# A change to a kernel

A Trainium2 kernel in raw Bass. Each change is traced through the code before it is run; then its result is given, and at the end why.

## The inputs

The reference program's inputs, by name, type and shape:

~~~text
L0_attn_x: float32 [2, 1024, 512]
L0_attn_Wq: float32 [512, 512]
L0_attn_bq: float32 [512]
L0_attn_Wk: float32 [512, 512]
L0_attn_bk: float32 [512]
L0_attn_Wv: float32 [512, 512]
L0_attn_bv: float32 [512]
L0_attn_Wg: float32 [512, 512]
L0_attn_bg: float32 [512]
L0_attn_Wo: float32 [512, 512]
L0_attn_bo: float32 [512]
L0_ffn_Wr: float32 [512, 32]
L0_ffn_Wg: float32 [32, 512, 352]
L0_ffn_Wu: float32 [32, 512, 352]
L0_ffn_Wd: float32 [32, 352, 512]
L0_ffn_Wsg: float32 [512, 1408]
L0_ffn_Wsu: float32 [512, 1408]
L0_ffn_Wsd: float32 [1408, 512]
L0_ffn_Wse: float32 [512, 1]
L0_c: float32 [2, 512]
L0_wmod: float32 [512, 3072]
~~~

## The kernel

This version passes the check below. Parts that the changes do not touch are left out, as marked.

~~~python
import concourse.bass as bass
from concourse import mybir
from contextlib import ExitStack
F32 = mybir.dt.float32
F32R = mybir.dt.float32r
BF16 = mybir.dt.bfloat16
F16 = mybir.dt.float16
I32 = mybir.dt.int32
U32 = mybir.dt.uint32
ALU = mybir.AluOpType
ACT = mybir.ActivationFunctionType
P = 128
B, T, D = 2, 1024, 512
H, DK = 16, 32
CS = 64
KC = D // P
TPB = T // P
NT = B * TPB
HG = P // DK
# ... lines 20 to 23 left out
E, TOPK, CAP = 32, 4, 64
RW = E + 2
F, FS = 352, 1408
def raw(ap):
    return ap.bitcast(F32)
# ... lines 29 to 67 left out
class SharedFFN:
    def __init__(self, nc, io, scr, area, rows, psum, sem):
        self.nc, self.weights = nc, io["ws"]
# ... lines 71 to 73 left out
        self.hT = cut(GROUP * cols, SUB * 2 * D).rearrange("p (i s c t) -> p i s c t", i=SUB, s=2, c=KC)
        used = GROUP * cols + SUB * 2 * D
        self.guT = [cut(used + c * 2 * D, 2 * D).rearrange("p (s t) -> p s t", s=2) for c in range(GROUP)]
        self.ws_raw, self.gu = rows[:, 0:3 * D], rows[:, 3 * D:4 * D]
# ... lines 78 to 84 left out
    def load_gu(self, sp, n):
        if n:
            sp.wait_ge(self.wgu_lo, n)
        sp.dma_start(self.ws_raw[:, self.gu_w], self.weights[n][:, self.gu_w]).then_inc(self.wgu_in, 16)
    def load_down(self, sp, n):
        if n:
            sp.wait_ge(self.wdn_lo, n)
        sp.dma_start(self.ws_raw[:, self.down_w], self.weights[n][:, self.down_w]).then_inc(self.wdn_in, 16)
    def load_tokens(self, sp, s):
        sp.dma_start(raw(self.hT.rearrange("p i s c t -> p i (s c t)")), self.h2T[:, bass.ds(s * SUB, SUB), :])\
# ... lines 95 to 101 left out
    def gu_low(self, dve, n, c):
        dve.wait_ge(self.wgu_hi, n + 1)
        self.nc.vector.tensor_tensor(self.ws[c][:, 1, self.gu_w], self.ws_raw[:, self.gu_w],
                                     raw(self.ws[c][:, 0, self.gu_w]), ALU.subtract).then_inc(self.wgu_lo, 1)
    def down_low(self, dve, n, c):
        dve.wait_ge(self.wdn_hi, n + 1)
        self.nc.vector.tensor_tensor(self.ws[c][:, 1, self.down_w], self.ws_raw[:, self.down_w],
                                     raw(self.ws[c][:, 0, self.down_w]), ALU.subtract).then_inc(self.wdn_lo, 1)
    def multiply(self, which, r):
        w = lambda c: slice(which * D + c * P, which * D + (c + 1) * P)
        product(self.nc, self.pair[r][which],
                [((self.ws[r][:, 0, w(c)], self.ws[r][:, 1, w(c)]), (self.hT[:, :, 0, c, :], self.hT[:, :, 1, c, :]))
                 for c in range(KC)]).then_inc(self.gate_mm if which == 0 else self.up_mm, 1)
def attention(nc, io, scr):
    with ExitStack() as ctx:
        def sb(name, shape, dt=F32):
            return ctx.enter_context(nc.sbuf_tensor(name, shape, dt))
        def sem(name):
            return ctx.enter_context(nc.semaphore(name))
# ... lines 121 to 145 left out
        rows = io["rows"]
        xin = [rows[:, i * D:(i + 1) * D] for i in range(2)]
        xhat = sb("xhat", [P, D])
        h_buf = [rows[:, (2 + i) * D:(3 + i) * D] for i in range(2)]
        hT = [sb(f"hT{i}", [P, 2, KC, P], F32R) for i in range(2)]
# ... lines 151 to 172 left out
        waited_pool, waited_dve, waited_sp = (io[f"waited_{e}"] for e in ("pool", "dve", "sp"))
# ... lines 174 to 213 left out
        uses = {n: sum(slot[x] == slot[n] for x in jobs[:i + 1]) for i, n in enumerate(jobs)}
# ... lines 215 to 226 left out
        with nc.Block() as block:
            @block.sync
            def _(sp):
# ... lines 230 to 255 left out
                def step(j, b):
# ... lines 257 to 260 left out
                    if real(j, b, 3):
                        jl, bl = lag(j, b, 3)
                        wait_tile(sp, x2_done, j, b, 3)
                        sp.sem_inc(waited_sp, 1)
# ... lines 265 to 271 left out
                    if real(j, b, 3):
                        jl, bl = lag(j, b, 3)
                        wait_tile(sp, h2T_lo, j, b, 3)
                        sp.dma_start(scr["h2T"][bl, jl], raw(h2T[:]).rearrange("p s c t -> p (s c t)"))\
# ... lines 276 to 295 left out
            def _(pool):
# ... lines 297 to 310 left out
                def sine(j, b, n):
                    wait_tile(pool, (q_out if n == "q" else k_out), j, b)
                    wait_tile(pool, rope_done[n], j, b, 1)
                    pool.sem_inc(waited_pool, 1)
# ... lines 315 to 318 left out
                def step(j, b):
# ... lines 320 to 330 left out
                    if real(j, b, -2):
                        jn, bn = lag(j, b, -2)
                        wait_tile(pool, mv1_done, j, b, -2)
                        pool.sem_inc(waited_pool, 1)
# ... lines 335 to 349 left out
                    if real(j, b, 2):
                        jl, bl = lag(j, b, 2)
                        wait_tile(pool, mv2_done, j, b, 2)
                        pool.sem_inc(waited_pool, 1)
# ... lines 354 to 369 left out
            def _(act):
# ... lines 371 to 388 left out
                def step(j, b):
# ... lines 390 to 408 left out
                    if real(j, b, -1):
# ... lines 410 to 412 left out
                        nc.scalar.copy(hT[bn][:, 0], bank[0][:].rearrange("p (c t) -> p c t", c=KC)).then_inc(hT_hi, 1)
# ... lines 414 to 423 left out
            def _(dve):
# ... lines 425 to 429 left out
                def prepare(part):
# ... lines 431 to 437 left out
                    for n in parts[part]:
                        if n in MODS:
                            modulation(n)
                        else:
                            dve.wait_ge(hi_done, split_no[n] + 1)
                            nc.vector.tensor_tensor(w_lo[n][:], stage[slot[n]].rearrange("p (c n) -> p c n", c=KC),
                                                    raw(w_hi[n][:]), ALU.subtract).then_inc(lo_done, 1)
                    if part == 0:
                        dve.wait_ge(csilu_act, 2)
                        nc.vector.tensor_tensor(wr_lo[:], proj[:, 0:KC * RW].rearrange("p (c n) -> p c n", c=KC),
                                                raw(wr_hi[:]), ALU.subtract).then_inc(csilu_ready, 1)
                        dve.wait_ge(csilu_ready, 2)
                        dve.wait_ge(const_ready, 6)
                    dve.wait_ge(mod_ready, 4 * sum(n in MODS for x in parts[:part + 1] for n in x))
                def modulation(n):
# ... lines 453 to 467 left out
                    for bb in range(B):
                        for top_half in range(2):
                            rows = slice(64 * top_half, 64 * top_half + 64)
                            target = x2[bb][rows, :] if n == "gb" else dst[n][rows, bb, :]
# ... lines 472 to 506 left out
                def step(j, b):
# ... lines 508 to 515 left out
                    if real(j, b, 3):
                        jl, bl = lag(j, b, 3)
                        wait_tile(dve, h2T_hi, j, b, 3)
                        nc.vector.tensor_tensor(h2T[:, 1], bank[2][:].rearrange("p (c t) -> p c t", c=KC),
                                                raw(h2T[:, 0]), ALU.subtract).then_inc(h2T_lo, 1)
# ... lines 521 to 532 left out
                    if real(j, b, 2):
                        wait_tile(dve, oT_hi, j, b, 2)
                        nc.vector.tensor_tensor(oT[:, 1], bank[3][:].rearrange("p (c t) -> p c t", c=KC),
                                                raw(oT[:, 0]), ALU.subtract).then_inc(oT_lo, 1)
# ... lines 537 to 540 left out
                    if real(j, b, -2):
# ... lines 542 to 545 left out
                        dve.sem_inc(waited_dve, 1)
# ... lines 547 to 553 left out
                    if real(j, b, -2):
# ... lines 555 to 557 left out
                        nc.vector.tensor_scalar(xhat[:], xin[bn], mv1[bn][:, 0:1], rs1[bn][:, 1:2],
                                                ALU.subtract, ALU.mult).then_inc(xhat_done, 1)
                    if real(j, b, 0):
                        rotated(j, b, "q")
                    if real(j, b, 2):
# ... lines 563 to 577 left out
                        dve.sem_inc(waited_dve, 1)
# ... lines 579 to 581 left out
                    if real(j, b, -1):
                        jn, bn = lag(j, b, -1)
                        wait_tile(dve, hT_hi, j, b, -1)
                        nc.vector.tensor_tensor(hT[bn][:, 1], bank[0][:].rearrange("p (c t) -> p c t", c=KC),
                                                raw(hT[bn][:, 0]), ALU.subtract).then_inc(hT_lo, 1)
                    if real(j, b, 2):
                        jl, bl = lag(j, b, 2)
                        wait_tile(dve, rs2_done, j, b, 2)
                        nc.vector.tensor_scalar(xhat2[:], x2[bl][:], mv2[bl][:, 0:1], rs2[bl][:, 1:2],
                                                ALU.subtract, ALU.mult).then_inc(xhat2_done, 1)
# ... lines 592 to 623 left out
            def _(pe):
# ... lines 625 to 652 left out
                def chunk_state(j, b, c):
# ... lines 654 to 659 left out
                    rows = slice(c * CS, (c + 1) * CS)
                    for g in range(NG):
                        last = nc.tensor.matmul(psS[:, g // 2, (g % 2) * SW:(g % 2 + 1) * SW],
                                                feat[bl][rows, D + g * P:D + (g + 1) * P],
                                                v_buf[bl][rows, g, :], start=True, stop=True)
                    last.then_inc(s_mm, 1)
                def step(j, b):
                    if real(j, b, 0):
                        wait_tile(pe, hT_lo, j, b)
                        project("k", bank[0][:], hT[b]).then_inc(k_mm, 1)
# ... lines 670 to 676 left out
                    if real(j, b, 0):
                        wait_tile(pe, g_out, j, b, 1)
                        project("v", bank[1][:], hT[b]).then_inc(v_mm, 1)
# ... lines 680 to 692 left out
                    if real(j, b, 0):
                        wait_tile(pe, k_out, j, b)
                        project("q", bank[0][:], hT[b]).then_inc(q_mm, 1)
# ... lines 696 to 714 left out
                    if real(j, b, 0):
                        wait_tile(pe, v_out, j, b)
                        project("g", bank[1][:], hT[b]).then_inc(g_mm, 1)
# ... lines 718 to 725 left out
                                last = nc.tensor.matmul(psN[c * CS:(c + 1) * CS, g // 2, (g % 2) * SW:(g % 2 + 1) * SW],
                                                        qT[:, g, c * CS:(c + 1) * CS], blocks[c][:, g, :],
                                                        start=True, stop=True)
                        last.then_inc(n_mm, 1)
                def begin_ffn(part):
                    if part == 1:
                        pe.wait_ge(shared.wgu_lo, 1)
                        pe.wait_ge(shared.hT_in, 16)
                        pe.wait_ge(q_out, NT)
                        shared.multiply(0, 0)
                        pe.wait_ge(g_out, NT)
                        shared.multiply(1, 0)
                run_steps(pe, step, prepare, begin_ffn)
FCH = FS // P
GROUP = 3
NGROUPS = -(-FCH // GROUP)
SUB = 4
UNITS = NT // SUB
XPU = 4
FIRST_X = 2
LAST_X = FIRST_X + E // XPU
TABLE_COLS = 8 + E + 2 * NT + P
FX = -(-F // P)
RAW_SLOTS = 4
S1 = CAP // 8
def chunks_of(g):
    return GROUP if g < NGROUPS - 1 else FCH - GROUP * (NGROUPS - 1)
def chunk_no(u, c, last):
    if last:
        return GROUP * UNITS * (NGROUPS - 1) + chunks_of(NGROUPS - 1) * (u - UNITS * (NGROUPS - 1)) + c
    return GROUP * u + c
def per_engine(order):
    fine = []
    for what, r in order:
        fine += [("mult", r), ("gu_lo", r)] if what == "up" else [(what, r)]
    return {"pe": order, "act": order, "pool": order, "dve": fine, "sp": [("hT", 0)]}
ROUTING0 = {
    "pe": [("gate", 1), ("up", 1), ("gate", 2), ("up", 2), ("down", 0),
           ("route", "positions"), ("down", 1), ("down", 2), ("down", 3)],
    "act": [("gate", 0), ("up", 0), ("first_gu", 2), ("route", "exp"), ("first_down", 1), ("gate", 1), ("up", 1),
            ("first_down", 2), ("gate", 2), ("up", 2)],
    "dve": [("mult", 0), ("gu_lo", 0), ("first_gu", 2), ("route", "softmax"), ("first_down", 1), ("mult", 1),
            ("gu_lo", 1), ("first_down", 2), ("mult", 2), ("gu_lo", 2), ("route", "one_hot"), ("route", "picks"), ("down", 0), ("down", 1), ("down", 2),
            ("down", 3), ("route", "digits")],
    "pool": [],
    "sp": [("hT", 0)],
}
ROUTING1 = {
    "pe": [("gate", 0), ("up", 0), ("gate", 1), ("up", 1), ("route", "tokens"), ("gate", 2), ("up", 2), ("down", 0),
           ("down", 1), ("down", 2), ("down", 3)],
    "act": [("gate", 0), ("up", 0), ("gate", 1), ("up", 1), ("gate", 2), ("up", 2),
            ("split_g", 4), ("split_u", 4)],
    "dve": [("route", "high"), ("mult", 0), ("gu_lo", 0), ("route", "low"), ("mult", 1), ("gu_lo", 1), ("route", "slots"),
            ("mult", 2), ("gu_lo", 2), ("down", 0), ("down", 1), ("down", 2), ("down", 3), ("split_g", 4),
            ("split_u", 4)],
    "pool": [("gather", 0), ("gather", 1)],
    "sp": [("route", "out"), ("first_x", 0), ("route", "columns"), ("first_x", 1), ("first_x", 2), ("hT", 0)],
}
WITH_X = {
    "pe": [("rows", 0), ("gate", 0), ("gu", 0), ("up", 0), ("mid", 0), ("gate", 1), ("exp_down", 0), ("gu", 1),
           ("up", 1), ("mid", 1), ("gate", 2), ("rows", 1), ("exp_down", 1), ("gu", 2), ("up", 2), ("mid", 2),
           ("exp_down", 2), ("down", 0), ("gu", 3), ("down", 1), ("down", 2), ("mid", 3), ("down", 3), ("exp_down", 3)],
    "act": [("rows", 0), ("split_d", 0), ("gate", 0), ("low", 0), ("silu", 0), ("split_g", 1), ("split_u", 1), ("up", 0), ("mid", 0),
            ("gate", 1), ("exp_down", 0), ("split_d", 1), ("low", 1), ("silu", 1), ("split_g", 2), ("split_u", 2),
            ("up", 1), ("mid", 1), ("gate", 2), ("rows", 1), ("exp_down", 1), ("split_d", 2), ("low", 2),
            ("silu", 2), ("split_g", 3), ("mid", 2), ("up", 2), ("split_u", 3), ("exp_down", 2), ("split_d", 3),
            ("low", 3), ("silu", 3), ("split_g", 4), ("split_u", 4), ("mid", 3), ("exp_down", 3)],
    "dve": [("rows", 0), ("split_d", 0), ("sum", 0), ("xmul", 0), ("mult", 0), ("split_g", 1), ("mid", 0), ("split_u", 1), ("gu_lo", 0),
            ("exp_down", 0), ("split_d", 1), ("sum", 1), ("xmul", 1), ("mult", 1), ("split_g", 2), ("mid", 1),
            ("split_u", 2), ("gu_lo", 1), ("rows", 1), ("exp_down", 1), ("split_d", 2), ("sum", 2), ("xmul", 2),
            ("mult", 2), ("mid", 2), ("gu_lo", 2), ("split_g", 3), ("split_u", 3), ("exp_down", 2), ("down", 0),
            ("split_d", 3), ("sum", 3), ("xmul", 3), ("down", 1), ("split_g", 4), ("down", 2), ("mid", 3),
            ("split_u", 4), ("down", 3), ("exp_down", 3)],
    "pool": [("ye_out", 0), ("ye_out", 1), ("gather", 0), ("gather", 1), ("ye_out", 2), ("ye_out", 3)],
    "sp": [("weights", 1), ("weights", 2), ("weights", 3), ("hT", 0), ("weights", 4)],
}
COMBINE4 = {
    "pe": [("gate", 0), ("up", 0), ("gate", 1), ("up", 1), ("gate", 2), ("up", 2), ("down", 0), ("down", 1),
           ("down", 2), ("down", 3)],
    "act": [("gate", 0), ("up", 0), ("gate", 1), ("up", 1), ("gate", 2), ("up", 2)],
    "dve": [("mult", 0), ("gu_lo", 0), ("combine", 0), ("mult", 1), ("gu_lo", 1), ("combine", 1), ("mult", 2),
            ("gu_lo", 2), ("combine", 2), ("down", 0), ("down", 1), ("down", 2), ("down", 3), ("combine", 3)],
    "pool": [("fetch", 2), ("fetch", 3), ("fetch", 4), ("fetch", 5)],
    "sp": [("hT", 0)],
}
COMBINE2 = {
    "pe": [("gate", 0), ("up", 0), ("gate", 1), ("up", 1), ("down", 0), ("down", 1), ("down", 2), ("down", 3)],
    "act": [("gate", 0), ("up", 0), ("gate", 1), ("up", 1)],
    "dve": [("mult", 0), ("gu_lo", 0), ("combine", 0), ("mult", 1), ("gu_lo", 1), ("combine", 1), ("down", 0),
            ("down", 1), ("down", 2), ("down", 3), ("times_gb", 0), ("times_gb", 1), ("times_gb", 2), ("times_gb", 3)],
    "pool": [("fetch", 2), ("fetch", 3), ("add_x2", 0), ("add_x2", 1), ("add_x2", 2), ("add_x2", 3)],
    "sp": [("x2", 0), ("hT", 0)],
}
LAST = {
    **COMBINE2,
    "dve": COMBINE2["dve"][:6] + [(what, r) for r in range(SUB) for what in ("down", "times_gb", "add_x2")],
    "pool": [],
    "sp": [("store", 1), ("x2", 0), ("last", 0), ("last", 1), ("last", 2), ("last", 3)],
}
def last_experts(order):
    return {e: [x for x in items if x[0] != "gather" and x[1] != 4] for e, items in order.items()}
def insert(items, at, after):
    out = []
    for x in items:
        new = at.get(x, [])
        out += [x] + new if after else new + [x]
    return out
def free_time(act):
    return "mid" if ("mid", 0) in act else "up"
def with_next_group(order, chunks):
    gu = [("new_gu", c) for c in range(chunks)]
    sp = order["sp"]
    if ("weights", 1) in sp:
        sp = insert(sp, {("weights", c + 1): [gu[c]] for c in range(chunks)}, False)
    else:
        sp = gu + sp
    return {**order, "act": insert(order["act"], {(free_time(order["act"]), c): [gu[c]] for c in range(chunks)}, True),
            "dve": insert(order["dve"], {("gu_lo", c): [gu[c]] for c in range(chunks)}, True),
            "sp": insert(sp, {("hT", 0): [("next_down", 0)]}, True)}
def with_new_down(order, chunks):
    new = [("new_down", c) for c in range(chunks)]
    later = lambda name: {(name, c - 1): [new[c]] for c in range(1, chunks)}
    sp = order["sp"]
    sp = insert(sp, {("weights", c): [new[c]] for c in range(1, chunks)}, True) \
        if ("weights", 1) in sp else new[1:] + sp
    return {**order, "act": insert(insert(order["act"], {("up", 0): [new[0]]}, False), later(free_time(order["act"])), True),
            "dve": insert(insert(order["dve"], {("mult", 0): [new[0]]}, False), later("gu_lo"), True), "sp": sp}
def run_units(eng, name, unit):
    def run(g, s, kind, order):
        unit(g, s, kind, order[name])
    run(0, 0, "routing0", ROUTING0)
    run(0, 1, "routing1", ROUTING1)
    run(0, 2, "experts", WITH_X)
    run(0, 3, "experts", with_next_group(WITH_X, chunks_of(1)))
    run(1, 0, "experts", with_new_down(WITH_X, chunks_of(1)))
    with eng.Fori(1, 3) as s:
        run(1, s, "experts", WITH_X)
    run(1, 3, "experts", with_next_group(WITH_X, chunks_of(2)))
    run(2, 0, "experts", with_new_down(WITH_X, chunks_of(2)))
    run(2, 1, "experts", last_experts(WITH_X))
# ... lines 866 to 871 left out
def ffn(nc, io, scr, out):
    with ExitStack() as ctx:
        def sb(name, shape, dt=F32):
            return ctx.enter_context(nc.sbuf_tensor(name, shape, dt))
        def sem(name):
            return ctx.enter_context(nc.semaphore(name))
# ... lines 878 to 884 left out
        gu, guT = shared.gu, shared.guT
        sig4 = sb("sig4", [P, SUB])
        wx_raw = sb("wx_raw", [P, RAW_SLOTS, FX * D])
        wx = [sb(f"wx_{n}", [P, 2, FX * D], F32R) for n in ("gate", "up", "down")]
        rows = [sb(f"token_rows{i}", [P, D]) for i in range(2)]
# ... lines 890 to 903 left out
        free = wx_raw[:].rearrange("p s n -> p (s n)")
# ... lines 905 to 913 left out
        one_hot = one_hot_flat.rearrange("p (t k e) -> p t k e", k=TOPK, e=E)
# ... lines 915 to 919 left out
        before = take(P // 2).bitcast(BF16)
# ... lines 921 to 923 left out
        pos_i, c0 = by_tile(rows[0][:].bitcast(I32)), by_tile(rows[1][:])
# ... lines 925 to 941 left out
        gu_hi, gu_lo = sem("gu_hi"), sem("gu_lo")
        dn_mm, dn_evac, sig4_done = sem("dn_mm"), sem("dn_evac"), sem("sig4_done")
        wx_in = [sem(f"wx_in{i}") for i in range(RAW_SLOTS)]
        wxg_hi, wxd_hi = sem("wxg_hi"), sem("wxd_hi")
        wxg_lo, wxd_lo = sem("wxg_lo"), sem("wxd_lo")
        tok_copied, rows_in = sem("tok_copied"), [sem(f"rows_in{i}") for i in range(2)]
        rows_mm, rows_hi, rows_lo = sem("rows_mm"), sem("rows_hi"), sem("rows_lo")
        xgu_mm, xlow, xsum, xadd = sem("xgu_mm"), sem("xlow"), sem("xsum"), sem("xadd")
        xsil, xgu_done = sem("xsil"), sem("xgu_done")
        mid_mm, mid_hi, mid_lo = sem("mid_mm"), sem("mid_hi"), sem("mid_lo")
        xd_mm, y_low, ye_add, ye_out = sem("xd_mm"), sem("y_low"), sem("ye_add"), sem("ye_out")
# ... lines 953 to 957 left out
        waited_pool, waited_pe = io["waited_pool"], io["waited_pe"]
# ... lines 959 to 964 left out
        def raw_value(m, x):
            per_unit = 64
            return per_unit * x + sum(32 if k % 3 == 2 else 16 for k in range(m % RAW_SLOTS, m + 1, RAW_SLOTS))
# ... lines 968 to 971 left out
        with nc.Block() as block:
            @block.sync
            def _(sp):
# ... lines 975 to 977 left out
                def load_matrix(x, m):
                    e, slot = x * XPU + m // 3, m % RAW_SLOTS
                    old_e, old = x * XPU + (m - RAW_SLOTS) // 3, (m - RAW_SLOTS) % 3
                    if not (isinstance(old_e, int) and old_e < 0):
                        if old == 2:
                            sp.wait_ge(wxd_lo, 2 + old_e + 1)
                        else:
                            sp.wait_ge(wxg_lo, 2 + 2 * old_e + old + 1)
                    if m % 3 < 2:
                        w = io["wg_x"] if m % 3 == 0 else io["wu_x"]
                        sp.dma_start(wx_raw[:, slot, 0:KC * F], w[e].rearrange("(p c) f -> p (c f)", c=KC))\
                          .then_inc(wx_in[slot], 16)
                    else:
                        w, full = io["wd_x"][e], F // P
                        sp.dma_start(wx_raw[:, slot, 0:full * D].rearrange("p (c n) -> p c n", n=D),
                                     w[0:full * P].rearrange("(c p) n -> p c n", p=P)).then_inc(wx_in[slot], 16)
                        sp.dma_start(wx_raw[0:F - full * P, slot, full * D:FX * D], w[full * P:F])\
                          .then_inc(wx_in[slot], 16)
                def unit(g, s, kind, order):
                    u = UNITS * g + s
                    x = u - FIRST_X
                    for what, r in order:
                        if (what, r) == ("route", "out"):
# ... lines 1001 to 1003 left out
                        elif what == "route":
# ... lines 1005 to 1008 left out
                        elif what == "first_x":
                            sp.wait_ge(r_pe, 2)
                            load_matrix(x, 3 * XPU + r)
                        elif what == "weights":
                            for m in range(3 * r, 3 * r + 3):
                                load_matrix(x, m)
                        elif what == "hT":
                            sp.wait_ge(up_mm, chunk_no(u, chunks_of(g), g == NGROUPS - 1))
                            nxt = (s + 1) % UNITS if isinstance(s, int) else s + 1
                            shared.load_tokens(sp, nxt)
                        elif what == "new_gu":
                            shared.load_gu(sp, GROUP * (g + 1) + r)
                        elif what == "next_down":
                            shared.load_down(sp, GROUP * (g + 1))
                        elif what == "new_down":
                            shared.load_down(sp, GROUP * g + r)
                        elif what == "x2":
                            if not (isinstance(s, int) and s == 0):
                                sp.wait_ge(x2_add, SUB * s)
                            else:
                                sp.wait_ge(wxg_lo, 2 + 2 * E)
                                sp.wait_ge(wxd_lo, 2 + E)
                            sp.dma_start(x2u, x2_tiles[:, bass.ds(s * SUB, SUB), :]).then_inc(x2u_in, 16)
                        elif what == "store":
                            sp.wait_ge(x2_add, SUB * s)
                            sp.dma_start(out_tiles[:, bass.ds((s - r) * SUB, SUB), :],
                                         acc[:, bass.ds((s - r) * SUB, SUB), :]).then_inc(out_done, 16)
                        elif what == "last":
                            i = s * SUB + r
                            sp.wait_ge(last_add, r + 1)
                            sp.dma_start(out_tiles[:, i:i + 1, :], acc[:, i:i + 1, :]).then_inc(out_done, 16)
                run_units(sp, "sp", unit)
                sp.wait_ge(out_done, 16 * (UNITS - 1 + SUB))
            @block.gpsimd
            def _(pool):
                pool.memset(xgu[:, F:FX * P], 0.0).then_inc(r_consts, 1)
                pool.memset(ones, 1.0).then_inc(r_consts, 1)
                def unit(g, s, kind, order):
                    u = UNITS * g + s
                    for what, r in order:
                        if what == "gather":
                            x = u - FIRST_X + 1
                            if r == 0:
                                pool.wait_ge(rows_mm, 1 + 2 * x)
                                pool.wait_ge(tok_moved, 32)
                                pool.tensor_copy(tok_now[:], tok_of_slot[:, bass.ds(x * 2, 2)]).then_inc(tok_copied, 1)
                                pool.wait_ge(tok_copied, x + 1)
                                pool.sem_inc(waited_pool, 1)
                            pool.indirect_dma_start(rows[r][:], None, h2_rows,
                                                    bass.IndirectOffsetOnAxis(tok_now[:, r:r + 1], 0))\
                                .then_inc(rows_in[r], 16)
                        elif what == "ye_out":
                            e = (u - FIRST_X) * XPU + r
                            pool.wait_ge(ye_add, 1 + e + 1)
                            pool.sem_inc(waited_pool, 1)
                            pool.dma_start(scr["ye"][e], ye[:]).then_inc(ye_out, 16)
                        elif what == "add_x2":
                            i = s * SUB + r
                            pool.wait_ge(x2u_in, 16 * (s + 1))
                            pool.wait_ge(gb_mul, i + 1)
                            pool.tensor_tensor(acc[:, i], acc[:, i], x2u[:, r], ALU.add).then_inc(x2_add, 1)
                        elif what == "fetch":
                            i = tile_no(kind, s, r)
                            if r == 0:
                                pool.wait_ge(wxg_lo, 2 + 2 * E)
                                pool.wait_ge(wxd_lo, 2 + E)
                            if not (isinstance(i, int) and i < 2):
                                pool.wait_ge(cm_step, TOPK * (i - 1))
                            pool.tensor_copy(slot_now[r % 2][:], slot_top[:, i, :]).then_inc(slot_copied, 1)
                            pool.wait_ge(ye_out, 16 * E)
                            pool.wait_ge(slot_copied, i + 1)
                            pool.sem_inc(waited_pool, 1)
                            for k in range(TOPK):
                                pool.indirect_dma_start(y_buf[r % 2][k], None, ye_rows,
                                                        bass.IndirectOffsetOnAxis(slot_now[r % 2][:, k:k + 1], 0))\
                                    .then_inc(y_in[r % 2][k], 16)
                run_units(pool, "pool", unit)
            @block.scalar
            def _(act):
                def unit(g, s, kind, order):
                    u, x = UNITS * g + s, UNITS * g + s - FIRST_X
                    e0 = x * XPU
                    for what, r in order:
                        if isinstance(r, int):
                            q, e = chunk_no(u, r, g == NGROUPS - 1), e0 + r
                        if what == "gate":
# ... lines 1095 to 1098 left out
                        elif what == "up":
# ... lines 1100 to 1102 left out
                            nc.scalar.copy(guT[r][:, 0], gu).then_inc(gu_hi, 1)
                        elif what == "first_gu":
                            shared.gu_high(act, r, r)
                        elif what == "first_down":
# ... lines 1107 to 1113 left out
                        elif what == "route" and r == "exp":
# ... lines 1115 to 1117 left out
                        elif what in ("split_g", "split_u"):
                            i = 0 if what == "split_g" else 1
                            slot = (3 * r + i) % RAW_SLOTS
                            act.wait_ge(xgu_mm, 1 + e)
                            act.wait_ge(wx_in[slot], raw_value(3 * r + i, x))
                            nc.scalar.copy(wx[i][:, 0, 0:KC * F], wx_raw[:, slot, 0:KC * F]).then_inc(wxg_hi, 1)
                        elif what == "split_d":
                            act.wait_ge(xd_mm, 1 + e)
                            slot = (3 * r + 2) % RAW_SLOTS
                            act.wait_ge(wx_in[slot], raw_value(3 * r + 2, x))
                            nc.scalar.copy(wx[2][:, 0], wx_raw[:, slot]).then_inc(wxd_hi, 1)
                        elif what == "rows":
                            act.wait_ge(rows_mm, 1 + 2 * x + r + 1)
                            act.wait_ge(xgu_mm, 1 + e0)
                            nc.scalar.copy(xs[r][:].rearrange("p h c m -> p c h m")[:, :, :, 0:CAP],
                                           psT[:].rearrange("p (c h m) -> p c h m", c=KC, h=2)).then_inc(rows_hi, 1)
                        elif what == "low":
                            act.wait_ge(xgu_mm, 1 + e + 1)
                            act.wait_ge(xadd, 1 + e)
                            nc.scalar.copy(low_g[:], psXG[CAP:P, 0:F]).then_inc(xlow, 1)
                            nc.scalar.copy(low_u[:], psXU[CAP:P, 0:F]).then_inc(xlow, 1)
                        elif what == "silu":
                            act.wait_ge(xsum, e + 1)
                            nc.scalar.activation(xg[:], xg[:], ACT.Silu).then_inc(xsil, 1)
                        elif what == "mid":
                            act.wait_ge(mid_mm, 1 + e + 1)
                            act.wait_ge(xd_mm, 1 + e)
                            nc.scalar.copy(xguT[:, :, 0:CAP], psT[:, 0:FX * CAP].rearrange("p (c m) -> p c m", c=FX))\
                                .then_inc(mid_hi, 1)
                        elif what == "exp_down":
                            act.wait_ge(xd_mm, 1 + e + 1)
                            act.wait_ge(ye_add, 1 + e)
                            nc.scalar.copy(low_y[:], psY[CAP:P, :]).then_inc(y_low, 1)
                run_units(act, "act", unit)
            @block.vector
            def _(dve):
                for s_, v_ in ((wxg_lo, 2), (wxd_lo, 2), (rows_lo, 1), (xadd, 1), (xgu_done, 1), (mid_lo, 1), (ye_add, 1)):
                    dve.sem_inc(s_, v_)
                links = [0]
                def link(ins):
                    links[0] += 1
                    ins.then_inc(r_chain, 1)
                    dve.wait_ge(r_chain, links[0])
                def route(r):
                    v = nc.vector
                    if r == "softmax":
                        dve.wait_ge(table_in, 16)
                        link(v.memset(free[:, used[0]:RAW_SLOTS * FX * D], 0.0))
                        link(v.reduce_max(small[:, 0], logits[:, :, 0:E], mybir.AxisListType.X))
                        v.tensor_tensor(prob, logits[:, :, 0:E], small[:, 0].unsqueeze(2).broadcast_to((P, NT, E)),
                                        ALU.subtract).then_inc(r_dve, 1)
                        dve.wait_ge(r_exp, 1)
                        link(v.reduce_sum(small[:, 1], prob, mybir.AxisListType.X))
                        link(v.reciprocal(small[:, 2], small[:, 1]))
                        link(v.tensor_tensor(prob, prob, small[:, 2].unsqueeze(2).broadcast_to((P, NT, E)), ALU.mult))
                        for t in range(NT):
                            last = v.max(top[:, t], prob[:, t])
                        link(last)
                        for t in range(NT):
                            last = v.max_index(top_i[:, t], top[:, t], prob[:, t])
                        link(last)
                    elif r == "one_hot":
                        link(v.tensor_copy(idx_f[:], top_i[:, :, 0:TOPK]))
                        link(v.tensor_tensor(one_hot, idx_f[:].unsqueeze(3).broadcast_to((P, NT, TOPK, E)),
                                             iota_e.unsqueeze(1).unsqueeze(1).broadcast_to((P, NT, TOPK, E)), ALU.is_equal))
                        link(v.tensor_copy(before, tables[:, TABLE_COLS - P:TABLE_COLS]))
                        with nc.allow_low_precision("zeros and ones"):
                            v.tensor_reduce(by_tile(mask), one_hot.rearrange("p t k e -> p t e k"),
                                            axis=mybir.AxisListType.X, op=ALU.add).then_inc(r_dve, 1)
                    elif r == "picks":
# ... lines 1188 to 1190 left out
                        link(v.tensor_tensor(picked, one_hot, pos.unsqueeze(2).broadcast_to((P, NT, TOPK, E)), ALU.mult))
# ... lines 1192 to 1201 left out
                    elif r == "digits":
# ... lines 1203 to 1215 left out
                    elif r == "low":
# ... lines 1217 to 1228 left out
                def unit(g, s, kind, order):
                    u, x = UNITS * g + s, UNITS * g + s - FIRST_X
                    e0 = x * XPU
                    for what, r in order:
                        if isinstance(r, int):
                            q, e = chunk_no(u, r, g == NGROUPS - 1), e0 + r
                        if what == "mult":
                            dve.wait_ge(up_mm, q + 1)
                            dve.wait_ge(sil_done, q + 1)
                            if not (isinstance(q, int) and q == 0):
                                dve.wait_ge(gu_hi, q)
                                dve.wait_ge(gu_lo, q)
                            nc.vector.tensor_tensor(gu, sil[:], pair[r][1][:], ALU.mult).then_inc(gu_done, 1)
                        elif what == "gu_lo":
                            dve.wait_ge(gu_hi, q + 1)
                            nc.vector.tensor_tensor(guT[r][:, 1], gu, raw(guT[r][:, 0]), ALU.subtract).then_inc(gu_lo, 1)
                        elif what == "first_gu":
                            shared.gu_low(dve, r, r)
                        elif what == "first_down":
# ... lines 1248 to 1252 left out
                        elif what == "down":
# ... lines 1254 to 1257 left out
                                    dve.wait_ge(dn_evac, SUB * u)
                                nc.vector.tensor_copy(sig4[:], sig[:, bass.ds(s * SUB, SUB)]).then_inc(sig4_done, 1)
                                dve.wait_ge(sig4_done, u + 1)
                                if kind == "combine2":
                                    dve.wait_ge(cm_step, TOPK * (tile_no(kind, s, 1) + 1))
                            dve.wait_ge(dn_mm, SUB * u + r + 1)
                            if g == 0:
                                nc.vector.tensor_scalar(acc[:, i], down_bank[r][:], sig4[:, r:r + 1], None, ALU.mult)\
                                    .then_inc(dn_evac, 1)
                            else:
                                nc.vector.scalar_tensor_tensor(acc[:, i], down_bank[r][:], sig4[:, r:r + 1], acc[:, i],
                                                               ALU.mult, ALU.add).then_inc(dn_evac, 1)
                        elif what == "times_gb":
                            i = s * SUB + r
                            if r == 0:
                                dve.wait_ge(gb_in, 16)
                            dve.wait_ge(dn_evac, SUB * u + r + 1)
                            nc.vector.tensor_tensor(acc[:, i], acc[:, i], gb[:, s // 2, :], ALU.mult).then_inc(gb_mul, 1)
                        elif what == "add_x2":
                            i = s * SUB + r
                            if r == 0:
                                dve.wait_ge(x2u_in, 16 * UNITS)
                            dve.wait_ge(gb_mul, i + 1)
                            nc.vector.tensor_tensor(acc[:, i], acc[:, i], x2u[:, r], ALU.add).then_inc(last_add, 1)
                        elif what == "route":
                            route(r)
                        elif what in ("split_g", "split_u"):
                            i = 0 if what == "split_g" else 1
                            dve.wait_ge(wxg_hi, 2 * e + i + 1)
                            nc.vector.tensor_tensor(wx[i][:, 1, 0:KC * F], wx_raw[:, (3 * r + i) % RAW_SLOTS, 0:KC * F],
                                                    raw(wx[i][:, 0, 0:KC * F]), ALU.subtract).then_inc(wxg_lo, 1)
                        elif what == "split_d":
                            dve.wait_ge(wxd_hi, e + 1)
                            nc.vector.tensor_tensor(wx[2][:, 1], wx_raw[:, (3 * r + 2) % RAW_SLOTS], raw(wx[2][:, 0]),
                                                    ALU.subtract).then_inc(wxd_lo, 1)
                        elif what == "rows":
                            dve.wait_ge(rows_hi, 2 * x + r + 1)
                            v = xs[r][:].rearrange("p h c m -> p c h m")
                            nc.vector.tensor_tensor(v[:, :, :, CAP:P], psT[:].rearrange("p (c h m) -> p c h m", c=KC, h=2),
                                                    raw(v[:, :, :, 0:CAP]), ALU.subtract).then_inc(rows_lo, 1)
                        elif what == "sum":
                            dve.wait_ge(xlow, 2 * e + 2)
                            dve.wait_ge(xgu_done, 1 + e)
                            nc.vector.tensor_tensor(xg[:], psXG[0:CAP, 0:F], low_g[:], ALU.add).then_inc(xsum, 1)
                            nc.vector.tensor_tensor(xu[:], psXU[0:CAP, 0:F], low_u[:], ALU.add).then_inc(xadd, 1)
                        elif what == "xmul":
                            dve.wait_ge(xsil, e + 1)
                            dve.wait_ge(xadd, 1 + e + 1)
                            dve.wait_ge(mid_mm, 1 + e)
                            nc.vector.tensor_tensor(xgu[:, 0:F], xg[:], xu[:], ALU.mult).then_inc(xgu_done, 1)
                        elif what == "mid":
                            dve.wait_ge(mid_hi, e + 1)
                            nc.vector.tensor_tensor(xguT[:, :, CAP:P], psT[:, 0:FX * CAP].rearrange("p (c m) -> p c m", c=FX),
                                                    raw(xguT[:, :, 0:CAP]), ALU.subtract).then_inc(mid_lo, 1)
                        elif what == "exp_down":
                            dve.wait_ge(y_low, e + 1)
                            if not (isinstance(e, int) and e == 0):
                                dve.wait_ge(ye_out, 16 * e)
                            nc.vector.tensor_tensor(ye[:], psY[0:CAP, :], low_y[:], ALU.add).then_inc(ye_add, 1)
                        elif what == "combine":
                            i = tile_no(kind, s, r)
                            nc.vector.tensor_copy(w_now[:], w_top[:, i, :]).then_inc(w_copied, 1)
                            dve.wait_ge(w_copied, i + 1)
                            dve.wait_ge(dn_evac, SUB * u)
                            for k in range(TOPK):
                                if not (isinstance(i, int) and i + k == 0):
# ... lines 1324 to 1329 left out
            def _(pe):
                for s_ in (rows_mm, xgu_mm, mid_mm, xd_mm):
                    pe.sem_inc(s_, 1)
                def halves(ap, cols):
                    return ap[:, 0, cols], ap[:, 1, cols]
                def unit(g, s, kind, order):
                    u, x = UNITS * g + s, UNITS * g + s - FIRST_X
                    e0, nch = x * XPU, chunks_of(g)
                    first = isinstance(u, int) and u == 0
                    for what, r in order:
                        if isinstance(r, int):
                            q, e = chunk_no(u, r, g == NGROUPS - 1), e0 + r
                        if what in ("gate", "up"):
                            which = 0 if what == "gate" else 1
                            if what == "gate":
# ... lines 1345 to 1352 left out
                        elif what == "down":
                            if r == 0:
                                pe.wait_ge(wdn_lo, GROUP * g + nch)
                                pe.wait_ge(gu_lo, chunk_no(u, nch, g == NGROUPS - 1))
                            product(nc, down_bank[r], [(halves(guT[c], slice(r * P, (r + 1) * P)), halves(ws[c][:], down_w))
                                                      for c in range(nch)]).then_inc(dn_mm, 1)
                        elif what == "route" and r == "positions":
# ... lines 1360 to 1368 left out
                        elif what == "route":
# ... lines 1370 to 1375 left out
                        elif what == "rows":
                            pe.wait_ge(rows_in[r], 16 * (x + 1))
                            pe.wait_ge(mid_lo, 1 + e0 + 2 * r)
                            v = rows[r][:].rearrange("t (q c) -> t c q", c=KC)
# ... lines 1380 to 1382 left out
                        elif what == "gu":
                            pe.wait_ge(rows_lo, 1 + 2 * x + r // 2 + 1)
                            pe.wait_ge(wxg_lo, 2 + 2 * (e + 1))
                            pe.wait_ge(xadd, 1 + e)
                            for c in range(KC):
                                for ps, w in ((psXG, wx[0]), (psXU, wx[1])):
# ... lines 1389 to 1393 left out
                        elif what == "mid":
                            pe.wait_ge(xgu_done, 1 + e + 1)
                            if r in (0, 2):
                                pe.wait_ge(rows_lo, 1 + 2 * x + r // 2 + 1)
                            else:
                                pe.wait_ge(mid_lo, 1 + e)
                            pe.sem_inc(waited_pe, 1)
# ... lines 1401 to 1404 left out
                        elif what == "exp_down":
                            pe.wait_ge(mid_lo, 1 + e + 1)
                            pe.wait_ge(wxd_lo, 2 + e + 1)
                            pe.wait_ge(ye_add, 1 + e)
                            for c in range(FX):
                                k = min(P, F - c * P)
                                for part in range(2):
                                    last = nc.tensor.matmul(psY[:], xguT[0:k, c, :], wx[2][0:k, part, c * D:(c + 1) * D],
# ... lines 1413 to 1415 left out
def adaln_block(nc, ins, out):
# ... lines 1417 to 1424 left out
    with ExitStack() as ctx:
        both = {**ins, "logits": ctx.enter_context(nc.sbuf_tensor("logits", [P, NT, RW], F32)),
                "ident": ctx.enter_context(nc.sbuf_tensor("ident", [P, P], F32))}
        for e in ("pool", "dve", "sp", "pe"):
            both[f"waited_{e}"] = ctx.enter_context(nc.semaphore(f"waited_{e}"))
        both["area"] = ctx.enter_context(nc.sbuf_tensor("area", [P, 8 * KC * D], F32R))
        both["rows"] = ctx.enter_context(nc.sbuf_tensor("rows", [P, 4 * D], F32))
        both["psum"] = ctx.enter_context(nc.psum_tensor("psum", [P, 8, D], F32))
        both["shared"] = SharedFFN(nc, ins, scr, both["area"], both["rows"], both["psum"],
                                   lambda name: ctx.enter_context(nc.semaphore(name)))
# ... lines 1435 to 1437 left out
def _layout(inputs):
# ... lines 1439 to 1447 left out
    rows, cols = np.arange(P)[:, None] // DK, np.concatenate([np.arange(P) // DK, np.arange(HG)])[None]
    d = {
# ... lines 1450 to 1452 left out
        "cos": per_tile(cos), "sin": per_tile(sin), "mask": (rows == cols).astype(np.float32),
# ... lines 1454 to 1482 left out
~~~

## The check

Each version is built for the chip and then run in the instruction-level simulator with its race detector on. The run must end, and the outputs must be finite and agree with the reference within bounds. A version can fail by a data race, a semaphore race, a deadlock, NaN or inf, wrong values, a read of memory that it has not written, or a refusal by the build. The simulator fills memory that was never written with NaN and refuses most reads of bytes that still belong to an earlier tile.

## Change 1, to the kernel above

~~~diff
--- before.py
+++ after.py
@@ -781,24 +781,24 @@
     "pool": [("gather", 0), ("gather", 1)],
     "sp": [("route", "out"), ("first_x", 0), ("route", "columns"), ("first_x", 1), ("first_x", 2), ("hT", 0)],
 }
-WITH_X = {
-    "pe": [("rows", 0), ("gate", 0), ("gu", 0), ("up", 0), ("mid", 0), ("gate", 1), ("exp_down", 0), ("gu", 1),
-           ("up", 1), ("mid", 1), ("gate", 2), ("rows", 1), ("exp_down", 1), ("gu", 2), ("up", 2), ("mid", 2),
-           ("exp_down", 2), ("down", 0), ("gu", 3), ("down", 1), ("down", 2), ("mid", 3), ("down", 3), ("exp_down", 3)],
-    "act": [("rows", 0), ("split_d", 0), ("gate", 0), ("low", 0), ("silu", 0), ("split_g", 1), ("split_u", 1), ("up", 0), ("mid", 0),
-            ("gate", 1), ("exp_down", 0), ("split_d", 1), ("low", 1), ("silu", 1), ("split_g", 2), ("split_u", 2),
-            ("up", 1), ("mid", 1), ("gate", 2), ("rows", 1), ("exp_down", 1), ("split_d", 2), ("low", 2),
-            ("silu", 2), ("split_g", 3), ("mid", 2), ("up", 2), ("split_u", 3), ("exp_down", 2), ("split_d", 3),
-            ("low", 3), ("silu", 3), ("split_g", 4), ("split_u", 4), ("mid", 3), ("exp_down", 3)],
-    "dve": [("rows", 0), ("split_d", 0), ("sum", 0), ("xmul", 0), ("mult", 0), ("split_g", 1), ("mid", 0), ("split_u", 1), ("gu_lo", 0),
-            ("exp_down", 0), ("split_d", 1), ("sum", 1), ("xmul", 1), ("mult", 1), ("split_g", 2), ("mid", 1),
-            ("split_u", 2), ("gu_lo", 1), ("rows", 1), ("exp_down", 1), ("split_d", 2), ("sum", 2), ("xmul", 2),
-            ("mult", 2), ("mid", 2), ("gu_lo", 2), ("split_g", 3), ("split_u", 3), ("exp_down", 2), ("down", 0),
-            ("split_d", 3), ("sum", 3), ("xmul", 3), ("down", 1), ("split_g", 4), ("down", 2), ("mid", 3),
-            ("split_u", 4), ("down", 3), ("exp_down", 3)],
-    "pool": [("ye_out", 0), ("ye_out", 1), ("gather", 0), ("gather", 1), ("ye_out", 2), ("ye_out", 3)],
-    "sp": [("weights", 1), ("weights", 2), ("weights", 3), ("hT", 0), ("weights", 4)],
-}
+WITH_X = {'pe': [('rows', 0), ('gate', 0), ('gu', 0), ('up', 0), ('mid', 0), ('gate', 1), ('exp_down', 0), ('gu', 1),
+        ('up', 1), ('mid', 1), ('gate', 2), ('rows', 1), ('exp_down', 1), ('gu', 2), ('up', 2), ('mid', 2),
+        ('exp_down', 2), ('down', 0), ('gu', 3), ('down', 1), ('down', 2), ('mid', 3), ('down', 3),
+        ('exp_down', 3)],
+ 'act': [('rows', 0), ('split_d', 0), ('gate', 0), ('low', 0), ('silu', 0), ('split_g', 1), ('split_u', 1),
+         ('mid', 0), ('up', 0), ('gate', 1), ('exp_down', 0), ('split_d', 1), ('low', 1), ('silu', 1),
+         ('split_g', 2), ('split_u', 2), ('mid', 1), ('up', 1), ('gate', 2), ('rows', 1), ('exp_down', 1),
+         ('split_d', 2), ('low', 2), ('silu', 2), ('split_g', 3), ('mid', 2), ('up', 2), ('split_u', 3),
+         ('exp_down', 2), ('split_d', 3), ('low', 3), ('silu', 3), ('split_g', 4), ('split_u', 4), ('mid', 3),
+         ('exp_down', 3)],
+ 'dve': [('rows', 0), ('sum', 0), ('xmul', 0), ('split_g', 1), ('mid', 0), ('split_u', 1), ('mult', 0),
+         ('gu_lo', 0), ('exp_down', 0), ('sum', 1), ('xmul', 1), ('split_g', 2), ('mid', 1), ('split_u', 2),
+         ('mult', 1), ('gu_lo', 1), ('rows', 1), ('exp_down', 1), ('sum', 2), ('xmul', 2), ('mid', 2), ('mult', 2),
+         ('gu_lo', 2), ('split_g', 3), ('split_u', 3), ('exp_down', 2), ('down', 0), ('sum', 3), ('xmul', 3),
+         ('down', 1), ('split_g', 4), ('down', 2), ('mid', 3), ('split_u', 4), ('down', 3), ('exp_down', 3)],
+ 'pool': [('split_d', 0), ('ye_out', 0), ('split_d', 1), ('ye_out', 1), ('split_d', 2), ('gather', 0),
+          ('gather', 1), ('ye_out', 2), ('split_d', 3), ('ye_out', 3)],
+ 'sp': [('weights', 1), ('weights', 2), ('weights', 3), ('hT', 0), ('weights', 4)]}
 COMBINE4 = {
     "pe": [("gate", 0), ("up", 0), ("gate", 1), ("up", 1), ("gate", 2), ("up", 2), ("down", 0), ("down", 1),
            ("down", 2), ("down", 3)],
@@ -1043,6 +1043,7 @@
             def _(pool):
                 pool.memset(xgu[:, F:FX * P], 0.0).then_inc(r_consts, 1)
                 pool.memset(ones, 1.0).then_inc(r_consts, 1)
+                pool.sem_inc(wxd_lo, 2)
                 def unit(g, s, kind, order):
                     u = UNITS * g + s
                     for what, r in order:
@@ -1057,6 +1058,11 @@
                             pool.indirect_dma_start(rows[r][:], None, h2_rows,
                                                     bass.IndirectOffsetOnAxis(tok_now[:, r:r + 1], 0))\
                                 .then_inc(rows_in[r], 16)
+                        elif what == "split_d":
+                            pool.wait_ge(wxd_hi, (u - FIRST_X) * XPU + r + 1)
+                            pool.sem_inc(waited_pool, 1)
+                            pool.tensor_tensor(wx[2][:, 1], wx_raw[:, (3 * r + 2) % RAW_SLOTS], raw(wx[2][:, 0]),
+                                               ALU.subtract).then_inc(wxd_lo, 1)
                         elif what == "ye_out":
                             e = (u - FIRST_X) * XPU + r
                             pool.wait_ge(ye_add, 1 + e + 1)
@@ -1151,7 +1157,7 @@
                 run_units(act, "act", unit)
             @block.vector
             def _(dve):
-                for s_, v_ in ((wxg_lo, 2), (wxd_lo, 2), (rows_lo, 1), (xadd, 1), (xgu_done, 1), (mid_lo, 1), (ye_add, 1)):
+                for s_, v_ in ((wxg_lo, 2), (rows_lo, 1), (xadd, 1), (xgu_done, 1), (mid_lo, 1), (ye_add, 1)):
                     dve.sem_inc(s_, v_)
                 links = [0]
                 def link(ins):
@@ -1286,10 +1292,6 @@
                             dve.wait_ge(wxg_hi, 2 * e + i + 1)
                             nc.vector.tensor_tensor(wx[i][:, 1, 0:KC * F], wx_raw[:, (3 * r + i) % RAW_SLOTS, 0:KC * F],
                                                     raw(wx[i][:, 0, 0:KC * F]), ALU.subtract).then_inc(wxg_lo, 1)
-                        elif what == "split_d":
-                            dve.wait_ge(wxd_hi, e + 1)
-                            nc.vector.tensor_tensor(wx[2][:, 1], wx_raw[:, (3 * r + 2) % RAW_SLOTS], raw(wx[2][:, 0]),
-                                                    ALU.subtract).then_inc(wxd_lo, 1)
                         elif what == "rows":
                             dve.wait_ge(rows_hi, 2 * x + r + 1)
                             v = xs[r][:].rearrange("p h c m -> p c h m")
~~~

### Trace

**Step 1. The hunks in order.**
- `WITH_X["pe"]`: respelled, same items.
- `WITH_X["act"]`: `("mid", 0)` and `("mid", 1)` now stand before `("up", 0)` and `("up", 1)`.
- `WITH_X["dve"]`: all `split_d` items are gone. `("mult", r)` for r = 0, 1, 2 stands later, behind `("mid", r)` (and behind `split_u` for r = 0, 1).
- `WITH_X["pool"]`: gains `("split_d", 0..3)`. `WITH_X["sp"]` keeps its items.
- Pool prologue: `pool.sem_inc(wxd_lo, 2)`. The DVE prologue loses `(wxd_lo, 2)`.
- Pool gains a `split_d` branch (`wxd_hi`, `waited_pool`, `wx[2]`, `wx_raw`, `wxd_lo`). DVE loses its own.
- Indirectly touched: `with_next_group`, `with_new_down` and `last_experts`, which build lists out of `WITH_X`.

**Step 2. Is the subtraction legal on Pool?** It reads `wx_raw[:, slot]` and `raw(wx[2][:, 0])` and writes `wx[2][:, 1]`. All three are SBUF, 128 partitions by FX*D = 3*512 = 1536 elements. No PSUM operand appears, so the Trainium skill's PSUM page, by which GpSimd cannot reach PSUM, is not offended. The output dtype is F32R; the Trainium skill does not say how Pool writes that dtype, so a small doubt stays open.

**Step 3. Are the bytes ready for Pool?** For expert e, Pool waits `wxd_hi >= e + 1`. That increment is on Act's `nc.scalar.copy(wx[2][:, 0], wx_raw[:, slot])`, issued after `act.wait_ge(xd_mm, 1 + e)` and the `wx_in[slot]` wait. Slots for r = 0, 1, 2, 3 are 2, 1, 0, 3 in both engines. Act reads the full slot, including partitions 96 to 127 of the last chunk, so any writer ordered before Act is ordered before Pool as well. The old low half was last read by `exp_down` of e - 1, which `xd_mm >= 1 + e` covers.

**Step 4. Who overwrites afterwards?** SP refills a down slot only after `sp.wait_ge(wxd_lo, 2 + old_e + 1)`. PE reads after `pe.wait_ge(wxd_lo, 2 + e + 1)`. Act's next copy needs `xd_mm >= 1 + e + 1`, which PE raises only after that wait. Each of these names `wxd_lo` or follows from it, and none leans on DVE program order.

**Step 5. Counts on `wxd_lo`.** Pool adds 2, then 1 per expert. e = 0 gives 3, e = 15 gives 18, e = 31 gives 34 = 2 + E. Every printed increment is now on Pool, in order. Whether anything in omitted lines waits on `waited_pool` is not printed; the printed uses only increment it.

**Step 6. Pool order in a plain unit.** `split_d 1` sits behind `ye_out 0`. `ye_out 0` waits for DVE `exp_down 0`, which needs Act `exp_down 0`; Act does that before its `split_d 1`. `split_d 2` needs PE `exp_down 1`, which needs `split_d 1`, already issued. `gather 0` waits `rows_mm >= 1 + 2*(x+1)`, met by PE `rows 1`. `split_d 3` needs PE `exp_down 2`, fed by `split_d 2`. No cycle appears.

**Step 7. Act and DVE order in a plain unit.** Act `mid 0` waits `mid_mm`; PE runs `up 0` then `mid 0`, and `mid 0` needs `xgu_done` from DVE `xmul 0`, fed by Act `silu 0`. All of that precedes Act `mid 0`. DVE then does `split_u 1` and `mult 0`, after which Act `up 0` can copy `gu`. DVE `gu_lo 0` follows. The r = 1 trip has the same form, and r = 2 only moves `mult 2` behind `mid 2`. A plain unit runs, as far as the printed waits show.

**Step 8. What does `with_next_group` build?** For unit (0, 3), `free_time` returns `"mid"`, so Act holds `mid 0, new_gu 0, up 0`. Does `new_gu 0` still follow the reads of `ws[0]`? Act has passed `mid_mm`, and PE issued `up 0` before `mid 0`. The Trainium skill's TensorE page says matmuls complete in program order. DVE has `mult 0, gu_lo 0, new_gu 0`; SP's `load_gu` for the next chunk waits `wgu_lo`. The order among `new_gu 0, 1, 2` is ascending on all three engines, so this helper survives.

**Step 9. What does `with_new_down` build?** Unit (1, 0) calls `with_new_down(WITH_X, chunks_of(1))`, with chunks = 3. The inner call `insert(order["act"], {("up", 0): [new[0]]}, False)` puts `new_down 0` just before `up 0`:
`split_u 1, mid 0, new_down 0, up 0, gate 1, ...`
The outer call uses `later("mid")` = {`("mid", 0)`: `new_down 1`, `("mid", 1)`: `new_down 2`}, inserted after:
`split_u 1, mid 0, new_down 1, new_down 0, up 0, gate 1, ..., mid 1, new_down 2, up 1`.
Before the change the list ran `split_u 1, new_down 0, up 0, mid 0, new_down 1`. Act now meets chunk 1 before chunk 0.

On DVE the inner insert is before `("mult", 0)` and the later ones are after `("gu_lo", 0)` and `("gu_lo", 1)`: `new_down 0, mult 0, gu_lo 0, new_down 1`. That stays ascending. SP has `weights 1, new_down 1, weights 2, new_down 2`.

**Step 10. Follow the numbers in unit (1, 0).** With g = 1, `new_down 0` is n = 3, and its raw weights came from `("next_down", 0)` in unit (0, 3) by `load_down(sp, 3)`. `new_down 1` is n = 4. SP runs `load_down(sp, 4)`: `sp.wait_ge(self.wdn_lo, 4)` before the DMA. `wdn_lo` stands at 3 from chunks 0 to 2. The fourth increment is DVE's `down_low` for n = 3, behind `dve.wait_ge(self.wdn_hi, 4)`. The fourth `wdn_hi` should come from Act's high copy of n = 3, which now sits behind Act's `new_down 1`.

Act's handler is left out. Its natural wait is for the DMA of n = 4, `wdn_in` at 16*5 = 80; the printed increment in `load_down` is 16 per load, so `wdn_in` is at 64 until SP passes. Then Act waits for SP's load, SP waits for DVE's `wdn_lo`, DVE waits for `wdn_hi`, and Act cannot supply it. That is a closed ring of three engines on every schedule. Were the unseen wait missing, the copies would be out of order with stale weights instead, but a load without a wait is unlikely here.

**Step 11. Does another list rescue it?** Unit (2, 0) uses the same helper and would have the same swap, but the ring in (1, 0) comes first. Units 0 to 3 of group 0 contain no `new_down` item.

**Step 12. Weighing.** The Pool move itself closes through `wxd_hi` and `wxd_lo`, with only the F32R write on Pool left open. The moved `mid` in Act's list inverts `new_down 0` and `new_down 1` through the helper's anchors. The forecast is a hang in unit (1, 0), with Act held on the load of n = 4, SP on `wdn_lo >= 4` and DVE on `wdn_hi >= 4`.

Verdict before the run: it deadlocks (chance of passing: 4 in 100).

### Result

The version deadlocked.

~~~text
DeadlockException: Deadlock detected!
simulate(): machine quiescent with 7 timeline(s) still parked — deadlock:
  Core 0: DVE waits for ACT, ACT waits for SP, SP waits for DVE.
  The program has branches, so an instruction said to be still to come may never run.
  Core 0: DVE is stuck at I-5236 (TensorTensor, kernel.py:108): wdn_hi (Sem108) is 3 and must be >= 4. ACT I-4120 (TensorCopy, kernel.py:101) would add 1, but ACT is stuck at it; 7 more instructions would add to it.
  Core 0: ACT is stuck at I-4120 (TensorCopy, kernel.py:101): wdn_in (Sem107) is 64 and must be >= 80. SP I-2873 (DMACopy, kernel.py:92) would add 16, but SP is stuck at it; 6 more instructions would add to it.
  Core 0: SP is stuck at I-2873 (DMACopy, kernel.py:92): wdn_lo (Sem109) is 3 and must be >= 4. DVE I-5236 (TensorTensor, kernel.py:108) would add 1, but DVE is stuck at it; 7 more instructions would add to it.
  Core 0: PE is stuck at I-7311 (EventSemaphore, just before kernel.py:1404): xgu_done (Sem225) is 10 and must be >= 11. DVE I-5256 (TensorTensor, kernel.py:1309) would add 1, but comes 12 instructions after I-5236, where DVE is stuck; 18 more instructions would add to it.
  Core 0: PL is stuck at I-3280 (EventSemaphore, just before kernel.py:1070): ye_add (Sem231) is 9 and must be >= 10. DVE I-5248 (TensorTensor, kernel.py:1318) would add 1, but comes 7 instructions after I-5236, where DVE is stuck; 19 more instructions would add to it.
~~~

## Trying a fix

Steps 9 and 10 found it: `wdn_hi` 3 of 4 holds DVE, `wdn_in` 64 of 80 holds Act, `wdn_lo` 3 of 4 holds SP. A repair must put `new_down 0` before `new_down 1`; anchoring both on `free_time` keeps the moved `mid` and covers unit (2, 0).

~~~diff
--- before.py
+++ after.py
@@ -849,5 +849,5 @@
     sp = insert(sp, {("weights", c): [new[c]] for c in range(1, chunks)}, True) \
         if ("weights", 1) in sp else new[1:] + sp
-    return {**order, "act": insert(insert(order["act"], {("up", 0): [new[0]]}, False), later(free_time(order["act"])), True),
+    return {**order, "act": insert(insert(order["act"], {(free_time(order["act"]), 0): [new[0]]}, False), later(free_time(order["act"])), True),
             "dve": insert(insert(order["dve"], {("mult", 0): [new[0]]}, False), later("gu_lo"), True), "sp": sp}
 def run_units(eng, name, unit):
~~~

Act now runs `split_u 1, new_down 0, mid 0, new_down 1, up 0`. The fourth `wdn_hi` no longer needs the load of n = 4, so DVE raises `wdn_lo` to 4 and SP can load. `new_down 2` behind `mid 1` needs only `new_down 1` on DVE, behind `gu_lo 0`. Lists whose anchor is `up` stay as they were. The open risk is a later race from the Pool move that the hang hid. Chance of passing: 85 in 100.

The patched version passed the check.

The run confirms the cause and the cure: the ring no longer forms in unit (1, 0), and none forms in unit (2, 0); the patched version was not run on a chip. The Pool move and the moved `mid` items stay, and nothing of the change is given up. The branches that handle `new_down` on Act and DVE are left out, so only the run shows that their other waits suit the new places. The forecast's "needs only `new_down 1` on DVE" is too narrow: SP runs `("weights", 2)` before `("new_down", 2)`, and its `load_matrix` waits must pass as well.

## Why change 1 failed

Each engine's list runs in order, and chunks that share counting semaphores must come in the same order on Act, DVE and SP. The rule comes from the code: the two anchors in `with_new_down` assumed `up` before `mid`, and the old order of `("up", 0), ("mid", 0)` on Act protected them. A chip would hang too, since the Trainium skill's page on debugging hangs names unsatisfiable semaphore waits as a cause.

The trace in hindsight. The forecast was right, and steps 9 and 10 decided it. Where step 10 says that the fourth `wdn_hi` should come from the copy of n = 3, the message names the stuck copy of n = 4 as the next to add to it; Act can supply neither, so the ring is the same. Step 10 guessed the wait before Act's unprinted high copy, and the message confirms it.

Step 2's doubt about the F32R subtraction on Pool is settled for the build and the simulator: the patched version keeps it and its values passed. Step 5's question about unseen waits on `waited_pool` is not answered by reading, but in that run none stopped the program. The swap that step 11 sees in unit (2, 0) was not run by itself; the patched version passes through that unit with the new anchor.

To carry over. When items of an order table are swapped and helpers insert work before or after named items, expand every derived list and check that the inserted chunks keep the same order on each engine that shares their counting semaphores.
